# A change to a kernel

A Trainium2 kernel in Tile. Each change is traced through the code before it is run; then its result is given, and at the end why.

## The inputs

From the reference program:

~~~python
kernel_name = 'mk_cond_seq_d2_seqx_r4_2eda0f'
~~~

The reference program's inputs, by name, type and shape:

~~~text
x: float32 [128, 64, 256]
itok_B_0_2: int32 [128]
itok_B_0_15: int32 [128]
L0_cond_w1_nr: float32 [256, 256]
L0_cond_b1_nr: float32 [256]
L0_cond_w2_nr: float32 [256, 256]
L0_cond_b2_nr: float32 [256]
L0_cond_w1_tsr: float32 [256, 256]
L0_cond_b1_tsr: float32 [256]
L0_cond_w2_tsr: float32 [256, 256]
L0_cond_b2_tsr: float32 [256]
L0_cond_w1_sr: float32 [256, 512]
L0_cond_b1_sr: float32 [512]
L0_cond_w2_sr: float32 [512, 256]
L0_cond_b2_sr: float32 [256]
L0_cond_w3_sr: float32 [256, 256]
L0_cond_b3_sr: float32 [256]
L0_cond_gamma: float32 [256]
L0_cond_beta: float32 [256]
L1_cond_down_W: float32 [64, 256]
L1_cond_down_b: float32 [64]
L1_cond_up_W: float32 [256, 64]
L1_cond_up_b: float32 [256]
L1_cond_expert_W: float32 [16, 64, 64]
L1_cond_expert_b: float32 [16, 64]
L1_cond_domain_emb: float32 [16, 64]
L1_cond_ln_gamma: float32 [256]
L1_cond_ln_beta: float32 [256]
~~~

## The kernel

This version passes the check below.

~~~python
from contextlib import ExitStack
import numpy as np
import concourse.bass as bass
import concourse.bacc as bacc
import concourse.tile as tile
from concourse import mybir
from concourse.bass_utils import run_bass_kernel_spmd
F32 = mybir.dt.float32
F16 = mybir.dt.float16
I32 = mybir.dt.int32
U8 = mybir.dt.uint8
AF = mybir.ActivationFunctionType
ALU = mybir.AluOpType
AX = mybir.AxisListType
ET = mybir.EngineType
PSUM = bass.MemoryType.PSUM
P = 128
B, S, H, A, E = 128, 64, 256, 64, 16
SC = 64.0
EPS = 1e-5
NE = E + 2
LEAD = 5
NMAX = {"S": 32, "N": 34, "T": 32}
BASE = {"S": 0, "N": 32, "T": 66}
NT = 98
SLOTS = 4 * NT
FAR = 1000.0
BIG = 8192.0
YD = H + A
AHEAD = 3
LAST = 100
XBYTES = P * 2 * S * 4
UBYTES = P * 2 * H * 2
XMAX = (B - 1) * XBYTES
UMAX = (NE - 1) * UBYTES
class Pack:
    def __init__(self, **parts):
        self.at, n = {}, 0
        for k, a in parts.items():
            self.at[k] = (n, a.shape[1:])
            n += int(np.prod(a.shape[1:]))
        self.array = np.ascontiguousarray(
            np.concatenate([a.reshape(a.shape[0], -1) for a in parts.values()], axis=1)
        )
    def view(self, t, k):
        n, shape = self.at[k]
        v = t[:, n : n + int(np.prod(shape))]
        if len(shape) == 2:
            v = v.rearrange("p (a b) -> p a b", a=shape[0])
        return v
def layout(x, itok_B_0_2, itok_B_0_15, **w):
    f = lambda a: np.ascontiguousarray(np.asarray(a))
    w = {k.replace("L0_cond_", "").replace("L1_cond_", ""): f(v) for k, v in w.items()}
    two = lambda a: f(a.reshape(-1, P, a.shape[1]).transpose(1, 0, 2))
    col = lambda a: f(a.reshape(-1, P).T)
    rep = lambda a, n=P: f(np.broadcast_to(a.reshape(1, -1), (n, a.size)))
    r = np.arange(P, dtype=np.float32)
    packs = {
        "ids": Pack(cls=f(itok_B_0_2).reshape(B, 1), dom=f(itok_B_0_15).reshape(B, 1)),
        "pc": Pack(tri=(r[:, None] < r[None, :]).astype(np.float32), bid=r[:, None],
                   ident=np.eye(P, dtype=np.float32)),
        "pd": Pack(dwT=two(w["down_W"].T), gamc=col(w["gamma"]), betc=col(w["beta"]),
                   dwb=np.tile(w["down_b"], 2).reshape(P, 1), b1s=col(w["b1_sr"]), b2s=col(w["b2_sr"]),
                   b1n=col(w["b1_nr"]), b1t=col(w["b1_tsr"]), bos=col(w["b3_sr"]), bon=col(w["b2_nr"]),
                   bot=col(w["b2_tsr"])),
        "w1s": Pack(w=two(w["w1_sr"])),
        "wos": Pack(wo=two(w["w3_sr"]), woT=two(w["w3_sr"].T)),
        "w2s": Pack(w=two(w["w2_sr"])),
        "wn": Pack(w1=two(w["w1_nr"]), wo=two(w["w2_nr"]), woT=two(w["w2_nr"].T)),
        "wt": Pack(w1=two(w["w1_tsr"]), wo=two(w["w2_tsr"]), woT=two(w["w2_tsr"].T)),
        "rows": Pack(gam=rep(w["gamma"], 1), lng=rep(w["ln_gamma"], 1), lnb=rep(w["ln_beta"], 1)),
        "brow": Pack(n=rep(w["b2_nr"], 1), t=rep(w["b2_tsr"], 1), upb=rep(w["up_b"], 1), beta=rep(w["beta"], 1)),
        "ex": Pack(w=f(np.concatenate([w["expert_W"]] * 2, axis=1).transpose(1, 0, 2))),
        "eb": Pack(b=f(w["expert_b"].T), emb=f(w["domain_emb"].T)),
        "upT": Pack(w=f(np.concatenate([w["up_W"].T, w["up_W"].T], axis=0))),
    }
    arrays = {"xT": f(f(x).reshape(B, S, 2, P).transpose(0, 3, 2, 1)).reshape(B, P, 2 * S)}
    arrays.update({k: p.array for k, p in packs.items()})
    return arrays, packs
class Builder:
    def __init__(self, tc, nc, d, packs, out):
        self.tc, self.nc, self.d, self.packs, self.out = tc, nc, d, packs, out
    def sb(self, name, shape, dt=F32):
        return self.sp.tile(shape, dt, name=name)
    def load(self, name, eng=None, dt=F32, rows=None):
        src = self.d[name]
        n = rows or src.shape[0]
        t = self.sb("i_" + name, [n, src.shape[1]], dt)
        (eng or self.nc.sync).dma_start(t, src.to_broadcast([n, src.shape[1]]) if rows else src)
        pack = self.packs[name]
        return {k: pack.view(t, k) for k in pack.at}
    def build(self):
        tc = self.tc
        with ExitStack() as es:
            es.enter_context(tc.manual_schedule())
            self.sp = es.enter_context(tc.tile_pool(name="sp", bufs=1))
            self.pp = es.enter_context(tc.tile_pool(name="pp", bufs=1, space=PSUM))
            self.y = [self.pp.tile([P, 2, 512], F32, name=f"y{i}") for i in range(2)]
            self.hid = [self.pp.tile([P, 512], F32, name=f"hid{i}") for i in range(2)]
            self.pdTb = self.pp.tile([P, 4, P], F32, name="pdT")
            self.pdT = self.pdTb[:, 0]
            self.pup = self.pp.tile([P, 2, H], F32, name="pup")
            dp = es.enter_context(tc.tile_pool(name="dp", bufs=1, space=bass.MemoryType.DRAM))
            self.utd = dp.tile([NE, P, 2 * H], F16, name="utd")
            self.buffers()
            self.prologue()
            self.cascade()
    def buffers(self):
        t2 = lambda n, s, dt=F32: [self.sb(f"{n}{i}", s, dt) for i in range(2)]
        self.xr = [self.sb(f"xr{i}", [P, 4, 2 * S]) for i in range(AHEAD + 1)]
        self.xfirst = {(c, p): self.sb(f"xf{c}{p}", [P, 4, 2 * S]) for c in "NT" for p in range(AHEAD)}
        self.xh1, self.xl1 = t2("xh", [P, 2, 258], F16), t2("xl", [P, 2, 258], F16)
        self.xh, self.xl = ([t[:, :, 0:256] for t in ts] for ts in (self.xh1, self.xl1))
        self.g, self.gh, self.gl = t2("g", [P, 2, 256]), t2("gh", [P, 2, 256], F16), t2("gl", [P, 2, 256], F16)
        self.s1g = self.sb("s1g", [P, 4, 256])
        self.s1h, self.s1l = self.sb("s1h", [P, 4, 256], F16), self.sb("s1l", [P, 4, 256], F16)
        self.st = t2("st", [P, 12])
        self.v, self.rs, self.nm1 = t2("v", [P, 4]), t2("rs", [P, 4]), t2("nm1", [P, 2])
        self.ds = t2("ds", [P, 2, A])
        self.zt = t2("zt", [P, 2, H])
        self.hg, self.t1, self.t2 = t2("hg", [P, P]), t2("t1", [P, 2, P], F16), t2("t2", [P, 2, P], F16)
        self.u = t2("u", [P, 4, 2 * H], F16)
        self.y2, self.o = t2("y2", [P, 2, H]), t2("o", [P, 2, H])
        self.idx = {c: self.sb("idx" + c, [P, LEAD], I32) for c in "SNT"}
        self.lu = {c: self.sb("lu" + c, [1, 4], I32) for c in "SNT"}
        self.lf = self.sb("lf", [P, 1], F16)
    def split(self, src, hi, lo, scale=SC, dve=False):
        nc = self.nc
        if dve:
            nc.vector.tensor_scalar(hi, src, scale, None, ALU.mult)
        else:
            nc.scalar.activation(hi, src, AF.Copy, scale=scale)
        nc.vector.scalar_tensor_tensor(lo, src, scale, hi, ALU.mult, ALU.subtract)
    def split_pool(self, src, wide, hi, lo):
        nc = self.nc
        nc.scalar.activation(wide, src, AF.Copy, scale=SC)
        nc.scalar.activation(hi, src, AF.Copy, scale=SC)
        nc.gpsimd.tensor_tensor(lo, wide, hi, ALU.subtract)
    def prologue(self):
        nc, sb = self.nc, self.sb
        V = nc.vector
        ids = self.load("ids", dt=I32)
        pc = self.load("pc", eng=nc.scalar)
        exw = self.load("ex")["w"]
        upT = self.upT = self.load("upT", eng=nc.scalar)["w"]
        pd = self.pd = self.load("pd", eng=nc.scalar)
        w1s = self.load("w1s", eng=nc.scalar)["w"]
        w2s = self.load("w2s", eng=nc.scalar)["w"]
        self.ident, self.bid, self.tri = pc["ident"], pc["bid"], pc["tri"]
        rowS = sb("rowS", [P, 128])
        nc.gpsimd.iota(rowS, [[1, 128]], base=-int(FAR), channel_multiplier=0, allow_small_or_imprecise_dtypes=True)
        self.mhalf = sb("mhalf", [P, 4])
        nc.gpsimd.memset(self.mhalf, -0.5)
        warm = sb("warm", [P, 4])
        nc.scalar.activation(warm, self.mhalf, AF.Gelu)
        self.ut = sb("ut", [P, NE, 2 * H], F16)
        nc.gpsimd.memset(self.ut[A:P, :, H : 2 * H], 0.0)
        row = sb("row", [P, SLOTS])
        nc.gpsimd.iota(row, [[1, SLOTS]], base=0, channel_multiplier=0, allow_small_or_imprecise_dtypes=True)
        ones = sb("ones", [P, P])
        nc.gpsimd.memset(ones, 1.0)
        avg = sb("avg", [P, P])
        nc.gpsimd.memset(avg, 1.0 / H)
        base = sb("base", [P, 4])
        nc.gpsimd.memset(base[:, 0:1], 0.0)
        nc.gpsimd.memset(base[:, 1:2], 4.0 * BASE["N"])
        nc.gpsimd.memset(base[:, 2:3], 4.0 * BASE["T"])
        for i in range(2):
            nc.gpsimd.memset(self.t1[i][A:P], 1.0)
        self.W = {}
        for c in "NT":
            self.W[c + "b"] = sb("bias" + c, [P, YD], F16)
            nc.gpsimd.memset(self.W[c + "b"], 0.0)
        self.one16 = sb("one16", [P, P], F16)
        nc.gpsimd.memset(self.one16, 1.0)
        m = sb("m", [P, 4])
        V.tensor_scalar(m[:, 0:1], ids["cls"], 2, None, ALU.is_equal)
        bid16 = sb("bid16", [P, 1], F16)
        V.tensor_copy(bid16, self.bid)
        pr, pr2 = self.hid
        nc.tensor.matmul(pr[:, 0:1], self.tri, m[:, 0:1], start=True, stop=True)
        dS = sb("dS", [P, 1])
        V.scalar_tensor_tensor(dS, m[:, 0:1], -FAR, pr[:, 0:1], ALU.mult, ALU.add)
        oh = sb("oh", [P, SLOTS], F16)
        V.tensor_scalar(oh[:, 0:128], rowS, dS, None, ALU.is_equal)
        nc.tensor.matmul(pr2[0:1, 0:128], bid16, oh[:, 0:128], start=True, stop=True)
        self.tx = sb("tx", [1, 128], I32)
        V.tensor_scalar(self.tx, pr2[0:1, 0:128], float(XBYTES), None, ALU.mult)
        for p in range(AHEAD):
            self.fetch_x("S", p, self.values(self.tx[:, 4 * p : 4 * p + 4], XMAX))
            if p == 0:
                self.late_wos = self.load("wos")
        self.eb = self.load("eb")
        self.brow = self.load("brow", rows=33)
        rk, ms = sb("rk", [P, 8]), sb("ms", [P, 1])
        ti, ti2 = sb("ti", [P, 4], I32), sb("ti2", [P, 4], I32)
        tf = self.tf = sb("tf", [P, 4])
        cnt = sb("cnt", [P, 3])
        cnti = self.cnti = sb("cnti", [P, 6], I32)
        dest, ev = sb("dest", [P, 1]), sb("ev", [P, 4])
        ev16 = sb("ev16", [P, 1], F16)
        dg = sb("dg", [P, 2, A])
        dgc = self.dgc = sb("dgc", [P, 2, A])
        pdt = self.pdT
        b32 = sb("b32", [P, P], F16)
        self.idh, self.idl = sb("idh", [P, 2, P + A], F16), sb("idl", [P, 2, A], F16)
        def ranks():
            nc.tensor.matmul(pr[:, 0:4], self.tri, m, start=True, stop=True)
            nc.tensor.matmul(pr[:, 4:8], ones, m, start=True, stop=True)
        def average():
            for k in range(2):
                nc.tensor.matmul(pdt[:, 0:A], avg, dg[:, k], start=(k == 0), stop=(k == 1))
        ts, tt = V.tensor_scalar, V.tensor_tensor
        steps = [
            lambda: ts(m[:, 1:2], ids["cls"], 0, None, ALU.is_equal),
            lambda: ts(m[:, 2:3], ids["cls"], 1, None, ALU.is_equal),
            lambda: ts(ev[:, 0:1], ids["dom"], -1.0, float(E), ALU.max, ALU.min),
            lambda: V.tensor_reduce(ms, m[:, 0:3], AX.X, ALU.add),
            lambda: ts(ev[:, 1:2], ev[:, 0:1], -1.0, E + 1.0, ALU.is_equal, ALU.mult),
            lambda: ts(m[:, 3:4], ms, -1.0, 1.0, ALU.mult, ALU.add),
            ranks,
            lambda: ts(ev[:, 2:3], ev[:, 0:1], float(E), None, ALU.is_equal),
            lambda: ts(b32, self.bid.to_broadcast([P, P]), 32.0, -BIG, ALU.mult, ALU.add),
            lambda: tt(ev[:, 3:4], ev[:, 1:2], ev[:, 2:3], ALU.add),
            lambda: V.tensor_copy(rk, pr[:, 0:8]),
            lambda: tt(ev16, ev[:, 3:4], ev[:, 0:1], ALU.add),
            lambda: ts(ti, rk[:, 4:8], 3.0, None, ALU.add),
            lambda: tt(base[:, 0:3], base[:, 0:3], rk[:, 0:3], ALU.add),
            lambda: ts(ti2, ti, 2, None, ALU.arith_shift_right),
        ]
        steps2 = [
            lambda: V.tensor_copy(tf, ti2),
            lambda: ts(dg[:, 0], pd["dwT"][:, 0], pd["gamc"][:, 0:1], None, ALU.mult),
            lambda: ts(base[:, 3:4], tf[:, 1:2], 4.0, 4.0 * BASE["N"], ALU.mult, ALU.add),
            lambda: (ts(dg[:, 1], pd["dwT"][:, 1], pd["gamc"][:, 1:2], None, ALU.mult), average()),
            lambda: tt(base[:, 3:4], base[:, 3:4], rk[:, 3:4], ALU.add),
            lambda: V.tensor_copy(cnt, tf[:, 0:3]),
            lambda: tt(base, base, m, ALU.mult),
            lambda: tt(cnt[:, 1:2], tf[:, 1:2], tf[:, 3:4], ALU.add),
            lambda: V.tensor_reduce(dest, base, AX.X, ALU.add),
            lambda: ts(cnti[:, 0:3], cnt, float(LEAD), None, ALU.max),
            lambda: ts(oh, row, dest, None, ALU.is_equal),
            lambda: ts(cnti[:, 3:6], cnti[:, 0:3], 1, None, ALU.bitwise_and),
        ]
        for f in steps:
            f()
        ew = self.ew = sb("ew", [P, E, A], F16)
        nc.scalar.activation(ew, exw, AF.Copy, scale=SC)
        V.scalar_tensor_tensor(ew[A:P], exw[A:P], SC, ew[A:P], ALU.mult, ALU.subtract)
        self.uh, self.ul = sb("uh", [P, H], F16), sb("ul", [P, H], F16)
        self.split(upT, self.uh, self.ul)
        w1h, w1l = sb("w1sh", [P, 2, 2 * H], F16), sb("w1sl", [P, 2, 2 * H], F16)
        for k in range(2):
            self.split(w1s[:, k], w1h[:, k], w1l[:, k])
        self.W["S1"] = (w1h, w1l)
        self.b1 = sb("b1", [P, 4])
        bh, bl = self.xh1[0][:, :, 256], self.xl1[0][:, :, 256]
        V.tensor_copy(bh, pd["bos"])
        tt(bl, pd["bos"], bh, ALU.subtract)
        w2h, w2l = sb("w2sh", [P, 4, H], F16), sb("w2sl", [P, 4, H], F16)
        wide = sb("wide", [P, 4, H])
        self.expert_products(range(0, 3))
        for i in range(2):
            sl = slice(2 * i, 2 * i + 2)
            self.split_pool(w2s[:, sl], wide[:, sl], w2h[:, sl], w2l[:, sl])
            if i == 0:
                self.xsplit("S", 0)
        self.W["S2"] = (w2h, w2l)
        for f in steps2:
            f()
        nc.gpsimd.tensor_scalar(self.idh[:, 0, 0:P], self.ident, SC, None, ALU.mult)
        nc.gpsimd.tensor_scalar(self.idh[:, 1, A : A + P], self.ident, SC, None, ALU.mult)
        self.expert_splits(0)
        for k in range(2):
            tt(dgc[:, k], dg[:, k], pdt[:, 0:A], ALU.subtract)
        self.dest_ready = (row, oh, ev16, b32, bid16)
        self.expert_splits(1)
    def tables(self):
        nc, sb, V = self.nc, self.sb, self.nc.vector
        row, oh, ev16, b32, bid16 = self.dest_ready
        p1, p2 = self.pup.rearrange("p a b -> p (a b)"), self.pdTb.rearrange("p a b -> p (a b)")[:, 0:SLOTS]
        nc.tensor.matmul(p2[0:1], bid16, oh, start=True, stop=True)
        nc.tensor.matmul(p1[0:1, 0:SLOTS], ev16, oh, start=True, stop=True)
        self.tab = sb("tab", [1, NT + 1, 8], I32)
        nc.gpsimd.memset(self.tab[:, NT - AHEAD :, 0:4], 0)
        nc.gpsimd.memset(self.tab[:, 0, 4:8], 0)
        for o, ps, bytes_ in (
            (self.tab[:, 0 : NT - AHEAD, 0:4], p2[0:1, 4 * AHEAD :], XBYTES),
            (self.tab[:, 1:, 4:8], p1[0:1, 0:SLOTS], UBYTES),
        ):
            V.tensor_scalar(o, ps.rearrange("o (t j) -> o t j", j=4), float(bytes_), None, ALU.mult)
    def store_rows(self):
        nc, sb, V = self.nc, self.sb, self.nc.vector
        p1 = self.pdTb.rearrange("p a b -> p (a b)")
        r = sb("r32", [P, 1])
        for j in range(4):
            nc.gpsimd.iota(r[32 * j : 32 * j + 32], [[0, 1]], base=int(BIG), channel_multiplier=1,
                           allow_small_or_imprecise_dtypes=True)
        self.sidx = sb("sidx", [P, NT], I32)
        for j in range(4):
            s = slice(32 * j, 32 * j + 32)
            V.tensor_scalar(self.sidx[s], p1[s, 0:SLOTS].rearrange("p (t j) -> p t j", j=4)[:, :, j], r[s], None, ALU.add)
    def prep(self, c, w):
        self.split_first(c, w["w1"])
        self.out_products(c, w["woT"])
        self.out_weights(c, w["wo"])
    def out_products(self, c, woT):
        nc = self.nc
        pup = self.pup.rearrange("p a b -> p (a b)")
        for m in range(2):
            for k in range(2):
                nc.tensor.matmul(
                    pup[:, m * A : (m + 1) * A], woT[:, k, m * P : (m + 1) * P], self.dgc[:, k],
                    start=(k == 0), stop=(k == 1),
                )
        if c != "s":
            for k in range(2):
                nc.tensor.matmul(
                    pup[0:33, P : P + A], self.pd["bo" + c][:, k : k + 1].to_broadcast([P, 33]), self.dgc[:, k],
                    start=(k == 0), stop=(k == 1),
                )
    def out_weights(self, c, wo):
        sb, V = self.sb, self.nc.vector
        pup = self.pup.rearrange("p a b -> p (a b)")
        wd, br = sb(f"wd{c}", [P, 2, A]), sb(f"br{c}", [33, YD])
        V.tensor_copy(wd, pup[:, 0 : 2 * A].rearrange("p (m a) -> p m a", m=2))
        if c != "s":
            V.tensor_copy(br[:, P : P + A], pup[0:33, P : P + A])
        h, l = sb(f"wo{c}h", [P, 2, YD], F16), sb(f"wo{c}l", [P, 2, YD], F16)
        for s, o in ((slice(0, P), slice(0, P)), (slice(P, H), slice(P + A, YD))):
            self.split(wo[:, :, s], h[:, :, o], l[:, :, o], dve=True)
        self.split(wd, h[:, :, P : P + A], l[:, :, P : P + A], dve=True)
        self.W[c.upper() + "o"] = (h, l)
        if c == "s":
            return
        for s, o in ((slice(0, P), slice(0, P)), (slice(P, H), slice(P + A, YD))):
            V.tensor_copy(br[:, o], self.brow[c][:, s])
        bh, bl = sb(f"bh{c}", [33, YD], F16), sb(f"bl{c}", [33, YD], F16)
        self.split(br, bh, bl, dve=True)
        bias = self.W[c.upper() + "b"]
        V.tensor_copy(bias[0:1], bh[0:1])
        V.tensor_copy(bias[32:33], bl[32:33])
    def split_first(self, c, w):
        h, l = self.sb(f"w1{c}h", [P, 2, H], F16), self.sb(f"w1{c}l", [P, 2, H], F16)
        self.split(w, h, l)
        self.W[c.upper() + "1"] = (h, l)
    def factors(self):
        nc, V, row = self.nc, self.nc.vector, self.dest_ready[0]
        nn = NMAX["N"]
        nf = self.sb("nf", [P, nn])
        V.tensor_scalar(nf, row[:, 0:nn], self.tf[:, 1:2], None, ALU.is_lt)
        self.bn, self.nf16 = self.sb("bn", [P, 2, nn]), self.sb("nf16", [P, nn], F16)
        for k in range(2):
            V.tensor_scalar(self.bn[:, k], nf, self.pd["b1n"][:, k : k + 1], None, ALU.mult)
        V.tensor_copy(self.nf16, nf)
        self.sn = self.sb("sn", [P, nn])
        V.tensor_scalar(self.sn, nf, 1.0 / SC, None, ALU.mult)
    def expert_ps(self, i):
        t, b = ((0, 0), (1, 0), (0, 1), (1, 1), (0, 0), (1, 0), (1, 1), (1, 0))[i]
        return self.y[t][:, b].rearrange("p (e f) -> p e f", e=2)
    def expert_products(self, todo):
        nc, ew = self.nc, self.ew
        for i in todo:
            for j in range(2):
                w = ew[:, 2 * i + j]
                o = self.expert_ps(i)[:, j]
                for h in (0, A):
                    nc.tensor.matmul(o[h : h + A], w, self.uh, start=True, stop=False, tile_position=(0, h))
                for h in (0, A):
                    nc.tensor.matmul(o[h : h + A], w[0:A], self.ul[0:A], start=False, stop=True, tile_position=(0, h))
    def expert_splits(self, i):
        nc, ut = self.nc, self.ut
        s = slice(2 * i, 2 * i + 2)
        if i < E // 2:
            src, scale = self.expert_ps(i), 1.0 / SC
        else:
            src, scale = self.upT.unsqueeze(1).to_broadcast([P, 2, H]), SC
        nc.scalar.activation(ut[:, s, 0:H], src, AF.Copy, scale=scale)
        nc.vector.scalar_tensor_tensor(
            ut[0:A, s, H : 2 * H], src[0:A], scale, ut[0:A, s, 0:H], ALU.mult, ALU.subtract)
    def bias_operands(self):
        sb, V = self.sb, self.nc.vector
        self.bt, self.ub, self.dw2 = sb("bt", [A, NE]), sb("ub", [NE, H]), sb("dw2", [P, 2, 2, A])
        exb, emb = self.eb["b"], self.eb["emb"]
        V.tensor_tensor(self.bt[:, 0:E], exb, emb, ALU.add)
        V.tensor_copy(self.bt[:, E : E + 1], emb[:, 0:1])
        V.tensor_copy(self.bt[:, E + 1 : NE], emb[:, E - 1 : E])
        V.tensor_tensor(self.ub, self.brow["upb"][0:NE], self.brow["beta"][0:NE], ALU.add)
        for j in range(2):
            V.tensor_copy(self.dw2[:, :, j], self.pd["dwT"])
    def bias_products(self):
        nc = self.nc
        row, oh, ev16, b32, bid16 = self.dest_ready
        nc.tensor.matmul(self.pdTb.rearrange("p a b -> p (a b)")[:, 0:SLOTS], b32, oh, start=True, stop=True)
        nc.tensor.matmul(self.pup[0:NE, 0], self.bt, self.upT[0:A], start=True, stop=True)
        for k in range(2):
            nc.tensor.matmul(
                self.pup[:, 1, 0:1], self.dw2[:, k].rearrange("p a b -> p (a b)"), self.pd["betc"][:, k : k + 1],
                start=(k == 0), stop=(k == 1),
            )
    def biases(self):
        nc, sb, V, ut = self.nc, self.sb, self.nc.vector, self.ut
        self.db, bb = sb("db", [P, 1]), sb("bb", [NE, H])
        bbh, bbl = sb("bbh", [NE, H], F16), sb("bbl", [NE, H], F16)
        V.tensor_tensor(bb, self.pup[0:NE, 0], self.ub, ALU.add)
        V.tensor_tensor(self.db, self.pup[:, 1, 0:1], self.pd["dwb"], ALU.add)
        self.split(bb, bbh, bbl, dve=True)
        self.bb = bbh, bbl
    def read_counts(self):
        _, v = self.nc.values_load_multi_w_load_instructions(
            self.cnti[0:1, 0:6], min_val=0, max_val=max(NMAX.values()),
            skip_runtime_bounds_check_because="tile counts of at most 34",
        )
        self.counts = {
            c: self.nc.s_assert_within(n, LEAD, NMAX[c], skip_runtime_bounds_check_because="at least LEAD, see above")
            for c, n in zip("SNT", v[0:3])
        }
        self.odd = dict(zip("SNT", v[3:6]))
    def values(self, ap, hi, eng=ET.SP):
        _, v = self.nc.values_load_multi_w_load_instructions(
            ap, engines=[eng], min_val=0, max_val=hi,
            skip_runtime_bounds_check_because="batch numbers and expert rows worked out above",
        )
        return v
    def xbuf(self, c, p):
        return self.xfirst.get((c, p), self.xr[p % (AHEAD + 1)])
    def fetch_x(self, c, p, v):
        dst = self.xbuf(c, p)
        for j, n in enumerate(v):
            self.copy_from(dst[:, j], self.d["xT"], n, XBYTES)
    def copy_from(self, dst, src, start, size):
        src = src.rearrange("a p f -> (a p f)").bitcast(U8)[bass.ds(start, size)]
        self.nc.sync.dma_start(dst.bitcast(U8), src.rearrange("(p f) -> p f", p=P))
    def fetch_first(self, c, p):
        self.fetch_x(c, p, self.values(self.tab[:, BASE[c] + p - AHEAD, 0:4], XMAX))
    def fetch(self, c, p):
        v = self.values(self.tab[:, BASE[c] + p], XMAX)
        if p + AHEAD < NMAX[c]:
            self.fetch_x(c, p + AHEAD, v[0:4])
        return v[4:8]
    def fetch_u(self, c, p, v):
        for j in reversed(range(4)):
            e = self.nc.s_assert_within(v[j], 0, UMAX, skip_runtime_bounds_check_because="rows worked out above")
            dst = self.u[p % 2][:, j]
            if c == "S" and p < 2:
                self.nc.sync.dma_start(dst, self.ut[:, bass.ds(e // UBYTES, 1)].rearrange("p o f -> p (o f)"))
            else:
                self.copy_from(dst, self.utd, e, UBYTES)
    def xsplit(self, c, p):
        if p >= NMAX[c]:
            return
        nc = self.nc
        src = self.xbuf(c, p).rearrange("p j (k t) -> p k j t", k=2)
        h = self.xh[p % 2].rearrange("p k (j t) -> p k j t", j=4)
        l = self.xl[p % 2].rearrange("p k (j t) -> p k j t", j=4)
        if c == "S":
            for k in range(2):
                b = self.pd["bos"][:, k : k + 1]
                nc.scalar.activation(h[:, k], src[:, k], AF.Identity, bias=b)
                nc.vector.scalar_tensor_tensor(l[:, k], src[:, k], b, h[:, k], ALU.add, ALU.subtract)
        else:
            nc.scalar.activation(h, src, AF.Copy)
            nc.gpsimd.tensor_tensor(l, src, h, ALU.subtract)
    def mm3(self, out, w, m, rhs, nk):
        nc = self.nc
        (wh, wl), (rh, rl) = w, rhs
        order = [(a, rh, k) for k in range(nk) for a in (wh, wl)] + [(wh, rl, k) for k in range(nk)]
        for n, (a, b, k) in enumerate(order):
            nc.tensor.matmul(out, a[:, k, m * P : (m + 1) * P], b[:, k], start=(n == 0), stop=(n == 3 * nk - 1))
    def L1(self, c, p):
        nc = self.nc
        new = (c, p) == ("S", 0)
        x = (self.xh1[0], self.xl1[0]) if new else (self.xh[p % 2], self.xl[p % 2])
        for m in range(4 if c == "S" else 2):
            ps = self.hid[m % 2]
            if new:
                self.mm3(ps[:, 0:257], self.W["S1"], m, [t[:, :, 0:257] for t in x], 2)
                nc.vector.scalar_tensor_tensor(
                    self.b1[:, m : m + 1], ps[:, 256:257], -1.0 / SC, self.pd["b1s"][:, m : m + 1], ALU.mult, ALU.add)
            else:
                self.mm3(ps[:, 0:256], self.W[c + "1"], m, x, 2)
            ps = ps[:, 0:256]
            if c == "S":
                nc.scalar.activation(self.s1g[:, m], ps, AF.Gelu, bias=self.b1[:, m : m + 1], scale=1.0 / SC)
                if m % 2:
                    self.hl(*(t[:, m - 1 : m + 1] for t in (self.s1g, self.s1h, self.s1l)))
            elif c == "T":
                nc.scalar.activation(self.g[p % 2][:, m], ps, AF.Gelu, bias=self.pd["b1t"][:, m : m + 1], scale=1.0 / SC)
            else:
                nc.scalar.activation(
                    self.g[p % 2][:, m], ps, AF.Gelu, bias=self.bn[:, m, p : p + 1], scale=self.sn[:, p : p + 1])
    def hl(self, g, h, l):
        self.nc.scalar.activation(h, g, AF.Copy)
        self.nc.gpsimd.tensor_tensor(l, g, h, ALU.subtract)
    def ghi(self, p):
        self.nc.scalar.activation(self.gh[p % 2], self.g[p % 2], AF.Copy)
    def glo(self, p):
        self.nc.gpsimd.tensor_tensor(self.gl[p % 2], self.g[p % 2], self.gh[p % 2], ALU.subtract)
    def L2(self, p):
        nc = self.nc
        for m in range(2):
            ps = self.hid[m % 2][:, 0:256]
            self.mm3(ps, self.W["S2"], m, (self.s1h, self.s1l), 4)
            nc.scalar.activation(self.g[p % 2][:, m], ps, AF.Gelu, bias=self.pd["b2s"][:, m : m + 1], scale=1.0 / SC)
        self.ghi(p)
        self.glo(p)
    def X(self, c, p):
        nc = self.nc
        xh, xl = self.xh[p % 2], self.xl[p % 2]
        for par in range(2):
            y = self.y[p % 2][:, par]
            mm = lambda s, a, k, b, start=False: nc.tensor.matmul(
                y[:, s], a[:, k, par::2], b, start=start, stop=False)
            mid = slice(P, P + A)
            if c == "S":
                mm(slice(0, P + A), xh, 0, self.idh[:, 0], start=True)
                mm(slice(P + A, YD), xh, 1, self.idh[:, 1, A:])
                mm(mid, xh, 1, self.idh[:, 1, 0:A])
            else:
                f = self.one16
                if c == "N":
                    f = (self.lf if p >= LAST else self.nf16[:, p : p + 1]).to_broadcast([P, P])
                nc.tensor.matmul(y[:, 0:YD], f, self.W[c + "b"], start=True, stop=False)
                mm(slice(0, P + A), xh, 0, self.idh[:, 0])
                mm(slice(P, YD), xh, 1, self.idh[:, 1])
            for k in range(2):
                mm(mid, xh, k, self.idl[:, k])
            mm(slice(0, P + A), xl, 0, self.idh[:, 0])
            mm(slice(P, YD), xl, 1, self.idh[:, 1])
    def G(self, c, p):
        nc = self.nc
        wh, wl = self.W[c + "o"]
        gh, gl = self.gh[p % 2], self.gl[p % 2]
        for par in range(2):
            y = self.y[p % 2][:, par, 0:YD]
            order = [(gh, b, k) for k in range(2) for b in (wh, wl)] + [(gl, wh, k) for k in range(2)]
            for n, (a, b, k) in enumerate(order):
                nc.tensor.matmul(y, a[:, k, par::2], b[:, k], start=False, stop=(n == 5))
    def yv(self, p):
        y = self.y[p % 2][:, :, 0 : 2 * (P + A)].rearrange("p e (s c) -> p e s c", s=2)
        return y[:, :, :, 0:P]
    def stats1(self, p):
        V = self.nc.vector
        V.bn_stats(self.st[p % 2][:, 0:6], self.yv(p).rearrange("p e s c -> p s c e"))
    def var(self, back, fin):
        a, b = 0 if back else 2, 4 if fin else 2
        p = (back or fin)[1] % 2
        self.nc.vector.tensor_scalar(
            self.v[p][:, a:b], self.st[p][:, 2 + 3 * a : 3 * b : 3], 1.0 / H, SC * SC * EPS, ALU.mult, ALU.add)
    def pow(self, back, fin):
        a, b = 0 if back else 2, 4 if fin else 2
        p = (back or fin)[1] % 2
        self.nc.gpsimd.tensor_tensor(self.rs[p][:, a:b], self.v[p][:, a:b], self.mhalf[:, a:b], ALU.pow)
    def nmean1(self, p):
        self.nc.vector.scalar_tensor_tensor(
            self.nm1[p % 2], self.st[p % 2][:, 1:6:3], -1.0, self.rs[p % 2][:, 0:2], ALU.mult, ALU.mult)
    def dscale(self, p):
        for par in range(2):
            self.nc.scalar.activation(
                self.ds[p % 2][:, par], self.y[p % 2][:, par, P : P + A], AF.Copy, scale=self.rs[p % 2][:, par : par + 1],
            )
    def norm1(self, p):
        for par in range(2):
            self.nc.scalar.activation(
                self.zt[p % 2][:, par].rearrange("p (s c) -> p s c", s=2), self.yv(p)[:, par], AF.Identity,
                bias=self.nm1[p % 2][:, par : par + 1], scale=self.rs[p % 2][:, par : par + 1],
            )
    def dT(self, p):
        for par in range(2):
            self.nc.tensor.matmul(
                self.pdT[par * A : (par + 1) * A], self.ds[p % 2][:, par], self.ident, start=True, stop=True,
                tile_position=(0, par * A),
            )
    def dgelu(self, p):
        nc, t1, t2, g = self.nc, self.t1[p % 2], self.t2[p % 2], self.hg[p % 2]
        nc.scalar.activation(g, self.pdT, AF.Gelu, bias=self.db)
        for par, own in enumerate((slice(0, A), slice(A, P))):
            nc.scalar.activation(t2[own, par], g[own], AF.Copy)
        for par, own in enumerate((slice(0, A), slice(A, P))):
            nc.scalar.activation(t1[0:A, par], g[own], AF.Copy)
    def dlo(self, p):
        V, t2, g = self.nc.vector, self.t2[p % 2], self.hg[p % 2]
        for par, (own, other) in enumerate(((slice(0, A), slice(A, P)), (slice(A, P), slice(0, A)))):
            V.tensor_tensor(t2[other, par], g[own], t2[own, par], ALU.subtract)
    def up(self, p):
        nc = self.nc
        t1, t2, u = self.t1[p % 2], self.t2[p % 2], self.u[p % 2]
        for par in range(2):
            for n in range(2):
                for j in range(4):
                    s = slice(32 * j, 32 * j + 32)
                    o = self.pup[s, par]
                    if n == 0:
                        nc.tensor.matmul(o, t2[:, par, s], u[:, j, 0:H], start=True, stop=False, tile_position=(0, 32 * j))
                    else:
                        nc.tensor.matmul(
                            o, t1[0 : A + 2, par, s], u[0 : A + 2, j, H : 2 * H], start=False, stop=True,
                            tile_position=(0, 32 * j),
                        )
    def scaled(self, p):
        z = self.zt[p % 2]
        self.nc.vector.tensor_tensor(z, z, self.gam.unsqueeze(1).to_broadcast([P, 2, H]), ALU.mult)
    def second(self, p):
        self.nc.vector.tensor_tensor(self.y2[p % 2], self.zt[p % 2], self.pup, ALU.add)
    def stats2(self, p):
        V = self.nc.vector
        V.bn_stats(self.st[p % 2][:, 6:12], self.y2[p % 2].rearrange("p e c -> p c e"))
    def centred2(self, p):
        V, y2, st = self.nc.vector, self.y2[p % 2], self.st[p % 2]
        for par in range(2):
            V.scalar_tensor_tensor(
                y2[:, par], y2[:, par], st[:, 7 + 3 * par : 8 + 3 * par], self.lng, ALU.subtract, ALU.mult)
    def norm2(self, p):
        V, o, y2 = self.nc.vector, self.o[p % 2], self.y2[p % 2]
        for par in range(2):
            V.scalar_tensor_tensor(
                o[:, par], y2[:, par], self.rs[p % 2][:, 2 + par : 3 + par], self.lnb, ALU.mult, ALU.add)
    def store(self, c, p):
        if p >= LAST:
            k = self.tail.index(p)
            idx = self.idx[c][:, k : k + 1]
        else:
            idx = self.sidx[:, BASE[c] + p : BASE[c] + p + 1]
        inst = self.nc.gpsimd.indirect_dma_start(
            out=self.out.rearrange("b (r e) f -> (b r) (e f)", e=2),
            out_offset=bass.IndirectOffsetOnAxis(ap=idx, axis=0),
            in_=self.o[p % 2].rearrange("p e f -> p (e f)"), in_offset=None,
            bounds_check=B * 32 - 1, oob_is_err=False,
        )
        self.tc.declare_no_dep(inst.ins, group="stores", reason="each store is for batches of its own")
        self.tc.add_to_no_dep_group("stores", inst.ins)
    STEADY_S = "stats2 stats1 var dgelu pow store L2 early X dlo scaled L1 dscale centred2 nmean1 up second norm2 norm1 G dT xsplit"
    STEADY = "stats2 stats1 var dgelu pow store L1 X dlo scaled ghi xsplit dscale centred2 nmean1 up second norm2 norm1 glo G dT"
    FIRST_S = "stats2 stats1 var leave dgelu X x0 pow L2 dlo scaled dscale centred2 nmean1 up second norm2 norm1 dT L1 G ghi glo store xsplit"
    FIRST = "dgelu stats2 stats1 var leave pow X x0 G dlo scaled dscale centred2 nmean1 up second norm2 norm1 L1 ghi store glo dT xsplit"
    GAP = "stats2 stats1 var dgelu pow xsplit L1 dlo scaled dscale ghi centred2 nmean1 up second norm2 norm1 glo store dT"
    TAIL = "dgelu stats2 stats1 var leave pow X store G dlo scaled dscale centred2 nmean1 up second norm2 norm1 dT"
    BY_CLASS = "L1 early X G store xsplit x0".split()
    def body(self, tiles, order, at={}, x0=None, nxt=None):
        cur, prev, back, last, fin, out = tiles
        v = None
        crossing = prev and not (cur and cur[0] == prev[0])
        if cur and not crossing and cur not in (("S", 0), ("S", 1)):
            v = self.fetch(*cur)
        parts = {
            "stats2": (self.stats2, fin), "stats1": (self.stats1, back), "dgelu": (self.dgelu, last),
            "store": (self.store, out), "L2": (self.L2, prev), "X": (self.X, prev), "dlo": (self.dlo, last),
            "scaled": (self.scaled, last), "L1": (self.L1, cur), "early": (self.L1, cur), "ghi": (self.ghi, cur), "glo": (self.glo, cur),
            "dscale": (self.dscale, back), "centred2": (self.centred2, fin), "nmean1": (self.nmean1, back),
            "up": (self.up, last), "second": (self.second, last), "norm2": (self.norm2, fin),
            "norm1": (self.norm1, back), "G": (self.G, prev), "dT": (self.dT, back),
            "x0": (self.xsplit, x0), "xsplit": (self.xsplit, nxt),
        }
        for name in order.split():
            if name == "leave":
                if prev and prev[1] == self.tail[-1]:
                    self.leave2(prev[0])
            elif name in ("var", "pow"):
                if back or fin:
                    getattr(self, name)(back, fin)
            else:
                f, t = parts[name]
                if t:
                    f(*t) if name in self.BY_CLASS else f(t[1])
            if name in at:
                v = at[name]() or v
        if "fetch" in at:
            at["fetch"]()
        if crossing:
            self.fetch_u(*prev, self.values(self.lu[prev[0]], UMAX))
            if cur:
                self.fetch(*cur)
        elif prev:
            self.fetch_u(*prev, v)
        if "end" in at:
            at["end"]()
    def steady(self, c, p, at={}):
        t = [(c, p - i) if p >= i else None for i in range(6)]
        early = c == "S" and p in (1, 2)
        order = self.STEADY_S if c == "S" else self.STEADY
        order = order.replace(" L1" if early else " early", "")
        self.body(t, order, at, nxt=(c, p + 1))
    def cascade(self):
        tc, nc = self.tc, self.nc
        before = None
        for c in "SNT":
            if before is None:
                self.opening()
            else:
                self.turn(before, c)
            with ExitStack() as es:
                for p in range(LEAD, NMAX[c]):
                    es.enter_context(tc.If(self.counts[c] > p))
                    self.steady(c, p)
            before = c
        self.turn(before, None)
    def opening(self):
        nc = self.nc
        first = lambda c, p: lambda: self.fetch_first(c, p)
        def splits(*todo):
            for i in todo:
                self.expert_splits(i)
        def zero_mid():
            self.out_products("s", self.late_wos["woT"])
            self.expert_products(range(3, 6))
            for k, s in ((0, slice(P, P + A)), (1, slice(0, A))):
                self.split(self.dgc[:, k], self.idh[:, k, s], self.idl[:, k], dve=True)
        def zero_split():
            splits(2, 3)
            self.out_weights("s", self.late_wos["wo"])
        def zero_end():
            splits(4)
            self.bias_operands()
            self.tables()
            self.fetch("S", 0)
            return self.fetch("S", 1)
        def one_early():
            splits(5)
        def one_mid():
            self.expert_products(range(6, 8))
            self.bias_products()
        def loads():
            self.wn, self.wt = self.load("wn"), self.load("wt")
            rows = self.load("rows", rows=P)
            self.gam, self.lng, self.lnb = rows["gam"], rows["lng"], rows["lnb"]
            for i in range(2):
                nc.sync.dma_start(self.ut[A + i : A + i + 1, :, H : 2 * H], self.bb[i])
        def keep():
            nc.gpsimd.dma_start(self.utd.rearrange("e p f -> p e f"), self.ut)
            for p in range(AHEAD):
                self.fetch_first("N", p)
        def one():
            splits(6, 7, 8)
            self.biases()
            self.store_rows()
        def two():
            self.prep("n", self.wn)
            self.factors()
            nc.gpsimd.tensor_scalar(self.gam, self.gam, SC, None, ALU.mult)
        def three():
            self.prep("t", self.wt)
            self.read_counts()
        s = lambda p: ("S", p) if p >= 0 else None
        plan = (
            {"L1": zero_mid, "xsplit": zero_split},
            {"L2": zero_end, "early": one_early, "G": one_mid, "xsplit": one, "fetch": loads},
            {"xsplit": two, "end": keep},
            {"xsplit": three},
            {},
        )
        for p, at in enumerate(plan):
            self.steady("S", p, at)
    def turn(self, a, c):
        with self.tc.If(self.odd[a] == 1) as odd:
            self.change(a, c, LAST + 4, 1)
        with odd.Else():
            self.change(a, c, LAST + 5, 0)
    def change(self, a, c, L, gap):
        self.leave(a, L)
        tile = lambda q: (c, q) if q >= 0 else (a, L + 1 + q)
        if not c:
            for p in range(LEAD):
                t = [(a, L + 1 + p - i) if 1 + p <= i else None for i in range(6)]
                self.body(t, self.TAIL)
            return
        for p in range(-gap, LEAD):
            if p < 0 or (p == 0 and not gap):
                t = [None if gap else (c, 0)] + [(a, L + 1 - i) for i in range(1, 6)]
                self.body(t, self.FIRST_S if a == "S" else self.FIRST, x0=(c, 0), nxt=(c, 1) if not gap else None)
            elif p == 0:
                t = [(c, 0), None] + [(a, L + 1 - i) for i in range(1, 5)]
                self.body(t, self.GAP, nxt=(c, 1))
            else:
                t = [(c, p - i) if i <= p else (a, L + 1 + p - i + gap) if p - i + gap < 0 else None for i in range(6)]
                self.body(t, self.STEADY, nxt=(c, p + 1))
            if c == "N" and 0 <= p < AHEAD:
                self.fetch_first("T", p)
    def leave(self, a, L):
        n = self.counts[a]
        self.tail = [L - i for i in reversed(range(LEAD))]
        if a == "N":
            self.nc.vector.tensor_copy(self.lf, self.nf16[:, bass.ds(n - 1, 1)])
    def leave2(self, a):
        n = self.counts[a]
        self.nc.vector.tensor_copy(self.lu[a], self.tab[:, bass.ds(n + BASE[a], 1), 4:8].rearrange("o t j -> o (t j)"))
        self.nc.vector.tensor_copy(self.idx[a], self.sidx[:, bass.ds(n + (BASE[a] - LEAD), LEAD)])
def kernel(**inputs):
    arrays, packs = layout(**inputs)
    nc = bacc.Bacc("TRN2", target_bir_lowering=False, num_devices=1)
    d = {
        k: nc.dram_tensor(f"in_{k}", a.shape, mybir.dt.from_np(a.dtype), kind="ExternalInput").ap()
        for k, a in arrays.items()
    }
    out = nc.dram_tensor("out_0_dram", (B, S, H), F32, kind="ExternalOutput").ap()
    with tile.TileContext(nc) as tc:
        Builder(tc, nc, d, packs, out).build()
    r = run_bass_kernel_spmd(nc, [{f"in_{k}": a for k, a in arrays.items()}], core_ids=[0])
    return r.results[0]["out_0_dram"]
~~~

## The check

Each version is built for the chip and then run in the instruction-level simulator with its race detector on. The run must end, and the outputs must be finite and agree with the reference within bounds. A version can fail by a data race, a semaphore race, a deadlock, NaN or inf, wrong values, a read of memory that it has not written, or a refusal by the build. The simulator fills memory that was never written with NaN and refuses most reads of bytes that still belong to an earlier tile. Tile gives a tile its slot at its first write; tiles of one tag take their slots in the order in which the code first writes them, while other ready work may be reordered; a deadlock over slots is found when the kernel is built.

## Change 1, to the kernel above

~~~diff
--- before.py
+++ after.py
@@ -629,7 +629,7 @@
         )
         self.tc.declare_no_dep(inst.ins, group="stores", reason="each store is for batches of its own")
         self.tc.add_to_no_dep_group("stores", inst.ins)
-    STEADY_S = "stats2 stats1 var dgelu pow store L2 early X dlo scaled L1 dscale centred2 nmean1 up second norm2 norm1 G dT xsplit"
+    STEADY_S = "stats2 stats1 var dgelu pow store L2 early X dlo scaled L1 xsplit dscale centred2 nmean1 up second norm2 norm1 G dT"
     STEADY = "stats2 stats1 var dgelu pow store L1 X dlo scaled ghi xsplit dscale centred2 nmean1 up second norm2 norm1 glo G dT"
     FIRST_S = "stats2 stats1 var leave dgelu X x0 pow L2 dlo scaled dscale centred2 nmean1 up second norm2 norm1 dT L1 G ghi glo store xsplit"
     FIRST = "dgelu stats2 stats1 var leave pow X x0 G dlo scaled dscale centred2 nmean1 up second norm2 norm1 L1 ghi store glo dT xsplit"
~~~

### Trace

1. The diff has one hunk. In `STEADY_S` the word `xsplit` moves from the end to just after `L1`. It moves the writes of `xh[(p+1)%2]` and `xl[(p+1)%2]`. Through `if name in at: v = at[name]() or v` it also moves any hook keyed `"xsplit"`: `zero_split`, `one`, `two`, `three`. These touch the PSUM tiles `y0`, `y1`, `pup` and `pdTb`, and, among the SBUF tiles, `ut`, `bb`, `db`, `sidx`.

2. String edits: `order.replace(" L1" if early else " early", "")`. For p=1 and 2 this gives `early X dlo scaled xsplit dscale ...`; for other p it gives `X dlo scaled L1 xsplit dscale ...`. No other token contains either string, so both orders parse.

3. Does the moved split overwrite operands still in use? At p=5 it writes `xh[0]`. `L1` reads `xh[1]`, and `X(S,4)` reads `xh[0]` but is issued before `xsplit`. That is a tracked write after read with the reader first in program order. At p=1 it writes `xh[0]` for tile 2, and `X(S,0)` also stands earlier. The split data are intact on every trip.

4. Hook at p=0: `{"L1": zero_mid, "xsplit": zero_split}`. Only `cur` exists, so every part between `L1` and the old place does nothing. The emitted sequence is the same as before.

5. Hook at p=1: `{"L2": zero_end, "early": one_early, "G": one_mid, "xsplit": one, "fetch": loads}`. The old string had `G dT xsplit`, so `one_mid` preceded `one`. The new string has `xsplit ... G dT`, so `one` is emitted before `one_mid`. Does `one` read anything that `one_mid` writes?

6. `one_mid` runs `self.expert_products(range(6, 8))` and `self.bias_products()`. `one` runs `splits(6, 7, 8)`, `self.biases()` and `self.store_rows()`. Splits 6 and 7 read `expert_ps(6)` = `y[1][:,1]` and `expert_ps(7)` = `y[1][:,0]`. Their last writers are then products 3 and 5, full 512 columns each, issued in `zero_mid`. The values are finite, but they are experts 6, 7 and 10, 11, placed in the `ut` rows for 12 to 15. Dependencies follow the emitted order, so nothing makes `one` wait for the later matmuls.

7. `biases` does `V.tensor_tensor(bb, self.pup[0:NE, 0], self.ub, ALU.add)`, reading partitions 0..17, flat columns 0..255 of `pup`. Earlier writers: `out_products("s")` writes columns 0..127 on all partitions, and its `c != "s"` branch is skipped. `tables` writes `p1[0:1, 0:SLOTS]`, which is partition 0 only, columns 0..391. Partitions 1..17, columns 128..255 have no writer, because `matmul(self.pup[0:NE, 0], self.bt, ...)` is in `bias_products`, now later. No `up` has run, as `last` is None at p=1.

8. The next line reads `self.pup[:, 1, 0:1]`, flat column 256. Only partition 0 was written, by `tables`. Partitions 1..127 are unwritten, so `db` takes the simulator's NaN filling, as `bb` does. `db` is the bias of `dgelu`; `bb` goes through `bbh` and `bbl` into `ut` by the DMA in `loads`. Both feed every output.

9. `store_rows` reads `pdTb` on all partitions, columns 0..391. Writers so far: `average`, columns 0..63 on all partitions, and `tables`, partition 0. The rest is also unwritten, so `sidx` is formed from NaN as well. The matmul with `b32` that should fill it comes afterwards.

10. Could the PSUM accumulation bits alter this? The Trainium skill's PSUM page says that a clearing matmul clears bits and not data, and that bytes it does not write keep their old contents. The earlier matmuls in these banks therefore give no value to the untouched partitions and columns.

11. Hooks at p=2 and p=3: `two` uses `pup` when `last` is None, so nothing else needs it. `three` uses `pup` before `up` and `second` of the same body; its reads in `out_weights` precede the writes of `up`. Both are ordered and supply the names before their use at later tiles.

12. Weighing: the stale expert products are finite and would show only in a comparison. The unwritten PSUM bytes read in `biases` become NaN in `bb` and `db` on every schedule, well before any output. Operands stay legal and no wait cycle appears. The forecast is NaN on the way, with a reported unwritten read as the nearest alternative.

Verdict before the run: it produces NaN or inf (chance of passing: 2 in 100).

### Result

The version read memory that it had not written, or went out of bounds.

~~~text
RuntimeError: Attempt to read data for psum tensor pup_68 (id: 6) accessed memory that's partially uninitialized
~~~

## Trying a fix

Steps 5 to 9 already found this fault. The `pup` of the message is the tile that step 7's `biases` reads at p=1: partitions 1 to 17, columns 128 to 255 still lack the write from `one_mid`. The repair must put `one` after `G` again.

~~~diff
--- before.py
+++ after.py
@@ -744,7 +744,7 @@
         plan = (
             {"L1": zero_mid, "xsplit": zero_split},
-            {"L2": zero_end, "early": one_early, "G": one_mid, "xsplit": one, "fetch": loads},
-            {"xsplit": two, "end": keep},
-            {"xsplit": three},
+            {"L2": zero_end, "early": one_early, "G": one_mid, "dT": one, "fetch": loads},
+            {"dT": two, "end": keep},
+            {"dT": three},
             {},
         )
~~~

A hook fires even where its part has no tile, so `dT` runs `one` after `one_mid`, and before `loads` needs `bb`. `two` and `three` also regain their old place at the end of the order. Only the split itself stays early, after `X` has read the buffer it overwrites, as step 3 holds. No tile or byte is added. The small remaining risk is a synchronisation effect of the earlier split. Chance of passing: 95 in 100.

The patched version passed the check.

The run confirms that the reads of `biases` are covered once `one` follows `one_mid`; the patched version was not run on a chip. The patch cures the fault and gives up no part of the early split. No run tested the `two` and `three` lines alone, and step 11 finds neither at fault. "must put `one` after `G`" is too strong: moving `one_mid` to an earlier key, such as `"scaled"`, would by the order of the code also serve (not run).

## Why change 1 failed

The deciding rule comes from the code: `body` runs `at[name]()` right after the part of that name, so a hook follows its name's place in the order string. Before the change, `G` stood ahead of `xsplit`, which put the matmuls of `bias_products` before the reads in `biases`.

A chip would be harmed (not run): the PSUM page says old contents persist, so `bb` and `db` would be formed from stale bytes.

The trace in hindsight. The cause was right, but the forecast of the trace named the wrong kind of failure: NaN on the way, where the simulator refused the unwritten read itself, ranked only as "nearest alternative". Steps 5 and 7 decided the cause.

Step 8 is false in "`db` takes the simulator's NaN filling, as `bb` does", and step 12 in "become NaN in `bb` and `db` on every schedule": the read of `pup` stops the run, so neither is formed. Step 9's "`sidx` is formed from NaN as well" fails likewise, as `store_rows` comes after `biases`.

The stale expert products (step 6) and unwritten `pdTb` (step 9) were further faults; the patched version has neither, since `one_mid` again precedes `one`.

To carry over. When a change moves a name in an order string that also keys hooks, list the hooks on that name and check each against every hook and part that it now passes: it must still follow those that write the values it reads, still precede those that read the values it writes, overwrite nothing that one now placed later still reads, and have nothing that it writes overwritten by one now placed later before it is read. In this simulator, an unwritten PSUM read should be forecast as a refused read before any NaN.
